# A change to a kernel

A Trainium2 kernel in raw Bass. Each change is traced through the code before it is run; then its result is given, and at the end why.

## The inputs

From the reference program:

~~~python
kernel_name = 'mk_conv_preact_d4_conv_nhwc32_db3b4f'
~~~

The reference program's inputs, by name, type and shape:

~~~text
x: float32 [16, 224, 224, 32]
L0_conv_W: float32 [32, 2]
L0_conv_b: float32 [2]
L1_conv_W: float32 [4, 3, 3, 32, 32]
L1_conv_b: float32 [4, 32]
L2_conv_R_real: float32 [32, 32, 32, 32]
L2_conv_R_imag: float32 [32, 32, 32, 32]
L2_conv_W: float32 [32, 32]
L2_conv_b: float32 [32]
L3_conv_R_real: float32 [32, 32, 32, 32]
L3_conv_R_imag: float32 [32, 32, 32, 32]
L3_conv_W: float32 [32, 32]
L3_conv_b: float32 [32]
~~~

## The kernel

This version passes the check below. Parts that the changes do not touch are left out, as marked.

~~~python
import concourse.bass as bass
from concourse import mybir
from contextlib import ExitStack
import numpy as np
f32 = mybir.dt.float32
bf16 = mybir.dt.bfloat16
i32 = mybir.dt.int32
ALU = mybir.AluOpType
ACT = mybir.ActivationFunctionType
AX = mybir.AxisListType
SIZE = 224
C = 32
P = 128
HR = SIZE // 2
QG = P // C
NBLK = SIZE // QG
BANK = 512
MODES = 32
KP = 2 * MODES
MAXOFF = 28
EPS = 1e-5
NPIX = SIZE * SIZE // QG
RP = SIZE + 4
# ... lines 24 to 26 left out
def constants():
    r = np.arange(SIZE, dtype=np.float64)
    n = np.arange(MODES, dtype=np.float64)
    root = np.sqrt(1.0 / SIZE)
    ang = 2 * np.pi * np.outer(n, r) / SIZE
    wave = np.stack([np.cos(ang), -np.sin(ang)]) * root
    dct = np.cos(np.pi * (r[None, :] + 0.5) * n[:, None] / SIZE)
    dct *= np.where(n == 0, root, np.sqrt(2.0 / SIZE))[:, None]
    dctj = dct.reshape(MODES, 2, HR).transpose(2, 1, 0)
    fwd = wave.reshape(2, 2, 16, SIZE).transpose(1, 0, 2, 3).reshape(KP, SIZE)
# ... lines 37 to 44 left out
    inv = (wave * np.where(n == 0, 1.0, 2.0)[:, None]).reshape(KP, SIZE)
# ... lines 46 to 50 left out
    rows = np.zeros((QG, 32, 2, KP))
    for i in range(QG):
        for l in range(32):
            rows[i, l, 0] = wave.reshape(KP, SIZE)[:, QG * l + i]
            if l >= SKIP:
                rows[i, l, 1] = wave.reshape(KP, SIZE)[:, QG * (SECOND + l) + i]
    cols = np.zeros((2, 2, 32, 4, 2, MODES))
    for pair in range(4):
        for side in range(2 if pair < 3 else 1):
            for part in range(2):
                q0 = 64 * pair + 32 * side
                cols[side, part, :, pair, part] = dct[:, q0:q0 + 32].T
# ... lines 63 to 66 left out
    out = {
        "k_fwdr": fwdr.reshape(64, 4, KP), "k_dctj": dctj, "k_dcti": np.tile(dct, (4, 1)),
        "k_invs": np.tile(invs.reshape(KP, 2, P), (2, 1, 1)), "k_rowf": rows.reshape(P, 2, KP),
# ... lines 70 to 84 left out
    def __exit__(self, *failed):
        if failed[0] is None:
            self.nc.clear_and_free_semaphores(self.made)
            self.nc.all_engine_barrier()
def load_constants(nc, sb, tag, names):
    out = {}
    with Semaphores(nc) as sems, nc.Block() as block:
        const_loaded = sems.new(tag + "const_loaded")
        for key, (src, shape) in names.items():
            out[key] = sb(tag + key, shape, f32)
        @block.sync
        def _(sp):
            for key, (src, shape) in names.items():
                sp.dma_start(out[key][:], src).then_inc(const_loaded, 16)
            sp.wait_ge(const_loaded, 16 * len(names))
    return out
def shift_conv_forward(nc, NB, x, w1, b1, w0, b0, con, statm, xpad, x2s, spec):
    ctx = ExitStack()
    with Semaphores(nc) as sems, ctx:
        def sb(name, shape, dt=f32):
            return ctx.enter_context(nc.sbuf_tensor("A_" + name, shape, dt))
        def sem(name):
            return sems.new("A_" + name)
        CHQ = 28
        TILES = 16
# ... lines 110 to 125 stand in the diff
        rowspec = sb("rowspec", [P, NSPEC, BANK])
        colpart = sb("colpart", [64, BANK])
        junk = sb("junk", [P, TN], bf16)
        xsum = sb("xsum", [P, TILES])
        xsq = sb("xsq", [P, TILES])
        nx = sb("nx", [P, 1])
        addsum = sb("addsum", [P, TILES])
        convsum = [sb(f"convsum{i}", [P, UNITS]) for i in range(3)]
        convsq = [sb(f"convsq{i}", [P, UNITS]) for i in range(3)]
        mv = sb("mv", [P, 2])
        sm = sb("sm", [P, 32])
        lin = sb("lin", [P, 2])
        rm = sb("rm", [P, 8])
        cm = sb("cm", [P, MAXOFF])
        rmask = sb("rmask", [P, 8 * CHQ], bf16)
        cmask = sb("cmask", [P, 2 * CHQ], bf16)
        nbias = sb("nbias", [P, 1])
        nmean = sb("nmean", [P, 1])
        cbias = [sb(f"cbias{i}", [P, 1]) for i in range(3)]
        m1 = sb("m1", [P, 1])
        nk = [sb(f"nk{i}", [P, 1]) for i in range(3)]
        offi = sb("offi", [P, 2], i32)
        wsc = sb("wsc", [C, 2])
        specout = rowspec[:, 0, :]
        early = image[2]
# ... lines 151 to 155 left out
        cfull = sb("cfull", [P, 3, P], bf16)
        cedge = sb("cedge", [P, 3, C], bf16)
# ... lines 158 to 164 left out
        aps = [ctx.enter_context(nc.psum_tensor(f"A_aps{i}", [P, BANK], f32)) for i in range(2)]
        vps = ctx.enter_context(nc.psum_tensor("A_vps", [P, BANK], f32))
# ... lines 167 to 179 left out
        sign_full = sem("sign_full")
# ... lines 181 to 196 left out
        step = sem("step")
# ... lines 198 to 208 left out
        def x_at(k):
            return k + S_BY[[k < by for by in X_BY].index(True) - 1]
        def s_at(k, has_x):
            return k + (X_BY[[k < by for by in S_BY].index(True)] if has_x else 0)
# ... lines 213 to 218 left out
        def junk_place(has_v, has_x):
            place = {}
            for s in range(SLOTS):
                if has_v and 1 <= s <= UNITS:
                    place["y", s - 1] = len(place)
                for k in x_tiles(s) if has_x else ():
                    for op in x_ops(k):
                        place[op] = len(place)
            return place
        PLACE = {(v, h): junk_place(v, h) for v in (True, False) for h in (True, False)}
        STEADY = 2 * TILES + UNITS
        def junk_x(b, op):
            if isinstance(b, int) and b <= 1:
                return 2 * TILES * b + PLACE[False, True][op]
            return 4 * TILES + STEADY * (b - 2) + PLACE[True, True][op]
        def junk_y(b, n):
            if isinstance(b, int) and b >= NB - 2:
                return 4 * TILES + STEADY * (NB - 2) + UNITS * (b - NB + 2) + n
            return 4 * TILES + STEADY * b + PLACE[True, True]["y", n]
        def ring_base(b):
            if isinstance(b, int) and b == 0:
                return 0
            return 36 * b - 8
        def ring_o(b, n, half):
            if isinstance(b, int) and b == 0:
                return 2 * n + half
            return 4 + half if n == 0 else 8 + 2 * n + half
        def ring_t(k):
# ... lines 247 to 252 stand in the diff
            return lps(q)[:, lo:hi, 2 * CHQ * ch:2 * CHQ * (ch + 1)]
        @block.sync
        def _(sp):
            sp.wait_ge(setup, 1)
            for g in range(SIZE * C // BANK):
                sp.dma_start(xpad[0:29].rearrange("r q c -> r (q c)")[:, g * BANK:(g + 1) * BANK],
                             zrow).then_inc(pad_done, 16)
            sp.dma_start(xpad[29:29 + P].rearrange("r q c -> r (q c)"),
                         x[0, 0:P].rearrange("r q c -> r (q c)")).then_inc(pad_done, 16)
            def load(flat, k, slot):
                rows = flat.rearrange("(l f) c -> l (f c)", l=32)
                for i in range(QG):
                    first = i * SIZE + (k % 8) * CHQ
                    sp.dma_start(rin[slot][32 * i:32 * i + 32, :],
                                 rows[:, first * C:(first + CHQ) * C]).then_inc(in_full[slot], 16)
            def load_x(b, k, slot):
                load(x_pix[bass.ds(b * (SIZE * SIZE) + (k // 8) * (QG * SECOND * SIZE), P * SIZE), :], k, slot)
            def load_shifted(b, k, slot, back):
                if isinstance(b, int) and b == 0 and k < 8:
                    load(pad_pix[bass.ds(29 * SIZE - back, P * SIZE), :], k, slot)
                else:
                    load(x_pix[bass.ds(b * (SIZE * SIZE) + (k // 8) * (QG * SECOND * SIZE) - back, P * SIZE), :], k, slot)
            def store_spec(b):
                sp.wait_ge(spec_sb, b + 1)
                sp.sem_inc(off_seen, 1)
# ... lines 278 to 288 left out
            sp.wait_ge(pad_done, 16 * (SIZE * C // BANK + 1))
            def body(b, has_x, has_tail):
                back = None
                for s in range(SLOTS):
# ... lines 293 to 296 left out
                    for k in s_tiles(s):
                        if k == 0:
# ... lines 299 to 302 left out
                            back = dy * SIZE + dx
# ... lines 304 to 314 left out
            body(NB - 3, True, True)
            body(NB - 2, False, True)
            store_spec(NB - 2)
            store_spec(NB - 1)
            sp.wait_ge(spec_stored, 8 * 16 * NB)
        @block.tensor
        def _(pe):
            pe.wait_ge(setup, 2)
            nc.tensor.matmul(mps[:, 0:1], wtap[0:C, :, :], mones[0:C, :], start=True, stop=False)
            nc.tensor.matmul(mps[:, 0:1], braw[:, :, :], ones[0:4, 0:1], start=False, stop=True).then_inc(mean_out, 1)
            def ring_item(seq):
                if not isinstance(seq, int) or seq >= 2:
                    pe.wait_ge(a_copied, seq - 1)
            def average(k, mats):
                pe.wait_ge(mean_in, k)
                for out, lhs, rhs in mats:
                    last = nc.tensor.matmul(out, lhs, rhs, start=True, stop=True)
                last.then_inc(mean_out, 1)
            def statistics(b, i):
                k = 4 * (b + 1) + i
                if i == 1:
                    average(k, [(mps[:, 2:3], con["k_pair"][:], mv[:, 0:1]), (mps[:, 3:4], con["k_same"][:], mv[:, 0:1])])
                elif i == 2:
                    average(k, [(mps[:, 4:5], con["k_pair"][:], sm[:, 2:3])])
                elif i == 3:
# ... lines 340 to 371 stand in the diff
                edges(0, 1)
                whole(0, 1)
                whole(1, 1)
                edges(1, 0)
                whole(0, 2)
                whole(1, 2).then_inc(conv_full, 1)
            def turn_back(b, q, n):
                pe.wait_ge(conv_added, UNITS * b + n + 1)
                for half in range(2):
                    seq = ring_base(b) + ring_o(b, n, half)
                    ring_item(seq)
                    for l in range(4):
                        first = (2 * n + l // 2) * LPN + 2 * HR * half
                        last = nc.tensor.transpose(aps[half][0:HR, l * P:(l + 1) * P],
                                                   image[q][:, first:first + 2 * HR].rearrange("p (j s) -> p s j", s=2)[:, l % 2, :], con["k_ident"][:])
                    last.then_inc(a_full, 1)
            def forward_cols(b, q, p):
                if p == 0:
                    if not isinstance(b, int) or b > 0:
                        pe.wait_ge(spec_sb, b)
                elif p % 2 == 0:
                    pe.wait_ge(rowspec_full, b * NSPEC + p // 2)
                pe.wait_ge(a_copied, ring_base(b) + ring_o(b, 2 * p + 1, 1) + 1)
                for half in range(2):
                    for G in (2 * p, 2 * p + 1):
                        g = G % 4
                        last = nc.tensor.matmul(vps[32 * g:32 * g + 32, :], con["k_dctj"][:, half, :],
                                                tout[G % OUTS][:, half, :], start=(half == 0), stop=(half == 1),
                                                skip_group_check=True)
                last.then_inc(tout_read, 1)
            rs = rowspec[:, :, :].rearrange("p n (r c) -> p (n r) c", c=C)
            def turn_spec(b, k, seq):
# ... lines 404 to 407 left out
                for j in range(4):
                    last = nc.tensor.transpose(aps[k % 2][0:64, j * P:(j + 1) * P], rs[:, :, 16 * (k % 2) + 4 * (k // 2) + j], con["k_ident"][:])
                last.then_inc(a_full, 1)
            def forward_rows(b, k, seq):
# ... lines 412 to 414 left out
                side = slice(64 * (k % 2), 64 * (k % 2) + 64)
                for g in range(4):
                    last = nc.tensor.matmul(vps[side, P * (k // 2):P * (k // 2 + 1)], con["k_fwdr"][:, g, :], cols[:, g],
                                            start=(g == 0), stop=(g == 3), skip_group_check=True)
                last.then_inc(spec_full if k == 7 else col_read, 1)
# ... lines 420 to 427 left out
            def body(b, q, has_v, has_s, has_x, has_tail):
                for s in range(SLOTS):
                    if has_v and s < UNITS:
# ... lines 431 to 433 left out
                    if has_v and 1 <= s <= UNITS:
# ... lines 435 to 452 left out
        def _(act):
# ... lines 454 to 482 left out
            def store(b, q, g):
                act.wait_ge(conv_added, UNITS * b + 2 * g + 2)
                cols = slice(4 * LPN * g, 4 * LPN * (g + 1))
                act.dma_start(x2s[bass.ds(b, 1)].rearrange("o p m -> (o p) m")[:, cols], image[q][:, cols]).then_inc(stored[q], 16)
            def copy_rows(b, n):
# ... lines 488 to 490 left out
                rows = P if n < NSPEC - 1 else 64
                nc.scalar.activation(rowspec[0:rows, n, :], vps[0:rows, :], ACT.Copy).then_inc(rowspec_full, 1)
# ... lines 493 to 502 left out
            def square(b, q, n):
                if n == 0:
                    act.wait_ge(nk_ready, b + 1)
                act.wait_ge(conv_added, UNITS * b + n + 1)
                junk_free(junk_y(b, n))
                nc.scalar.activation(junk[:], image[q][:, 2 * LPN * n:2 * LPN * (n + 1)], ACT.Square,
# ... lines 509 to 512 left out
            def lower(b, q):
                act.wait_ge(fix_ready, b + 2)
                for strip in (image[q][:, 0:4 * LPN], lps(q)[:, 4:28, 0:2 * CHQ]):
                    last = nc.scalar.activation(strip, strip, ACT.Identity, bias=nbias[:])
                last.then_inc(fixed, 1)
# ... lines 518 to 521 left out
            def body(b, q, has_v, has_s, has_x, has_tail):
                for s in range(SLOTS):
                    if has_tail and s == 0:
                        copy_rows(b - 1, NSPEC - 1)
                    if has_v and 1 <= s <= UNITS:
# ... lines 527 to 534 left out
                    if has_v and 1 <= s <= UNITS:
# ... lines 536 to 559 left out
        def _(dve):
            at = {"base": 0, "n": 0}
            def link(ins):
                at["n"] += 1
                ins.then_inc(step, 1)
                dve.wait_ge(step, at["base"] + at["n"])
            nc.vector.memset(zrow, 0.0).then_inc(setup, 1)
            dve.wait_ge(wload, 16 * 7)
            link(nc.vector.tensor_scalar(wraw, wraw, 0.0, None, ALU.is_ge))
            link(nc.vector.tensor_tensor(wraw[:, 0:2], wraw[:, 0:2], wraw[:, 2:4], ALU.add))
            link(nc.vector.tensor_tensor(wsum, wraw[:, 0], wraw[:, 1], ALU.add))
            link(nc.vector.tensor_scalar(wsum, wsum, 2.0, -4.0, ALU.mult, ALU.add))
# ... lines 572 to 577 left out
            nc.vector.memset(cfull[:], 0.0)
            nc.vector.memset(cedge[:], 0.0)
            nc.vector.memset(rowspec[64:128, NSPEC - 1, :], 0.0)
            link(nc.vector.memset(sign[0][:], 1.0))
            link(nc.vector.memset(sign[1][:], 1.0))
            w4 = wsum[:, :, :].rearrange("p (h w) c -> p h w c", w=3)
            for i in range(QG):
                rows = slice(32 * i, 32 * i + 32)
                for o in range(max(0, i - 1), min(QG, i + 2)):
                    nc.vector.tensor_copy(cfull[rows, :, 32 * o:32 * o + 32], w4[rows, i - o + 1, :, :])
            nc.vector.tensor_copy(cedge[96:128, :, :], w4[96:128, 0, :, :])
            nc.vector.tensor_copy(cedge[0:32, :, :], w4[0:32, 2, :, :]).then_inc(setup, 1)
            dve.wait_ge(mean_out, 1)
            link(nc.vector.tensor_copy(bias[:], mps[:, 0:1]))
            def guess(b):
                dve.wait_ge(junk_done, junk_x(b, ("sum", 0)) + 1)
                nc.vector.tensor_scalar(nx[:], xsum[:, 0:1], -1.0 / TN, None, ALU.mult).then_inc(nx_ready, 1)
            def statistics(b, i, q):
                if i == 0:
# ... lines 597 to 599 left out
                    nc.vector.tensor_scalar(mv[:, 0:1], sm[:, 26:27], 1.0 / NPIX, None, ALU.mult)
                    link(nc.vector.tensor_scalar(sm[:, 28:29], sm[:, 26:27], 1.0 / NPIX, nx[:], ALU.mult, ALU.add))
                    link(nc.vector.tensor_tensor(sm[:, 29:30], sm[:, 28:29], sm[:, 28:29], ALU.mult))
                    link(nc.vector.scalar_tensor_tensor(out=mv[:, 1:2], in0=sm[:, 27:28], scalar=1.0 / NPIX, in1=sm[:, 29:30],
                                                        op0=ALU.mult, op1=ALU.subtract))
# ... lines 605 to 607 left out
                if i == 1:
                    link(nc.vector.tensor_copy(sm[:, 0:2], mps[:, 2:4]))
                    link(nc.vector.tensor_tensor(sm[:, 10:11], mv[:, 0:1], sm[:, 0:1], ALU.subtract))
                    link(nc.vector.scalar_tensor_tensor(out=sm[:, 2:3], in0=sm[:, 10:11], scalar=sm[:, 10:11], in1=mv[:, 1:2],
                                                        op0=ALU.mult, op1=ALU.add))
                    dve.sem_inc(mean_in, 1)
                if i == 2:
# ... lines 615 to 618 left out
                    link(nc.vector.scalar_tensor_tensor(out=lin[:, 1:2], in0=sm[:, 0:1], scalar=-1.0,
                                                        in1=lin[:, 0:1], op0=ALU.mult, op1=ALU.mult))
                    nc.vector.tensor_scalar(nmean[:], sm[:, 0:1], -1.0, None, ALU.mult)
                    nc.vector.tensor_tensor(nbias[:], sm[:, 0:1], lin[:, 0:1], ALU.mult).then_inc(fix_ready, 1)
                    link(nc.vector.scalar_tensor_tensor(out=sm[:, 11:12], in0=sm[:, 1:2], scalar=sm[:, 0:1],
                                                        in1=lin[:, 0:1], op0=ALU.subtract, op1=ALU.mult))
                    link(nc.vector.tensor_scalar(wsc[:], w0s[:], sm[0:C, 11:12], None, ALU.mult))
                    dve.sem_inc(mean_in, 1)
                if i == 3:
# ... lines 628 to 638 left out
                    link(nc.vector.tensor_scalar(rm[:], con["k_cols"][:], sm[:, 18:19], None, ALU.is_ge))
                    link(nc.vector.tensor_scalar(cm[:], con["k_rows"][:], sm[:, 19:20], None, ALU.is_ge))
# ... lines 641 to 644 left out
            def turn_x(q, k, slot, loaded):
                t, ch = divmod(k, 8)
                dve.wait_ge(in_full[slot], loaded)
                nc.vector.transpose(turned_view(image[q], SECOND * t, ch * CHQ, CHQ),
                                    flat_view(rin[slot][:, :])).then_inc(tile_turned, 1)
            def add_shifted(b, q, k, at_tile):
                t, ch = divmod(k, 8)
                if k == 0:
                    dve.wait_ge(fixed, b + 2)
                if k > 0 or not isinstance(b, int) or b >= 0:
                    dve.wait_ge(shift_added, TILES * (b + 1) + k)
                dve.wait_ge(in_full[at_tile % RING], tile_loaded(b, at_tile))
                nc.vector.transpose(moved[:, :].rearrange("p (l q s) -> p q l s", q=CHQ, s=2),
                                    flat_view(rin[at_tile % RING][:, :])).then_inc(tile_turned, 1)
                dve.wait_ge(tile_turned, tile_no(b, at_tile) + 1)
                m = moved[:, :].rearrange("p (l f) -> p l f", f=2 * CHQ)
                lo = 0 if t == 0 else 4
                if ch == 0:
                    link(nc.vector.scalar_tensor_tensor(out=m[:, lo:16, :], in0=m[:, lo:16, :], scalar=nmean[:],
                                                        in1=cmask[:].unsqueeze(1).to_broadcast([P, 16 - lo, 2 * CHQ]),
                                                        op0=ALU.add, op1=ALU.mult))
                    if t == 0:
                        link(nc.vector.tensor_tensor(moved[:, 0:8 * CHQ], moved[:, 0:8 * CHQ], rmask[:], ALU.mult))
                elif t == 0:
                    link(nc.vector.scalar_tensor_tensor(out=moved[:, 0:8 * CHQ], in0=moved[:, 0:8 * CHQ], scalar=nmean[:],
                                                        in1=rmask[:], op0=ALU.add, op1=ALU.mult))
                dst = tile_view(q, k)
# ... lines 672 to 679 stand in the diff
            def center(b):
                dve.wait_ge(shift_added, TILES * (b + 2))
                link(nc.vector.tensor_reduce(sm[:, 8:9], addsum[:], AX.X, ALU.add))
                dve.sem_inc(mean_in, 1)
            def centered(b, q):
                dve.wait_ge(mean_out, 4 * (b + 1) + 5)
                link(nc.vector.tensor_scalar(m1[:], mps[:, 8:9], 1.0 / NPIX, None, ALU.mult))
# ... lines 687 to 700 stand in the diff
                link(nc.vector.tensor_reduce(sm[:, 20:21], convsum[q][:], AX.X, ALU.add))
                link(nc.vector.tensor_reduce(sm[:, 21:22], convsq[q][:], AX.X, ALU.add))
                mean = statm[:, bass.ds(b, 1), 0:1].rearrange("p o s -> p (o s)")
                var = statm[:, bass.ds(b, 1), 1:2].rearrange("p o s -> p (o s)")
                link(nc.vector.tensor_scalar(sm[:, 22:23], sm[:, 20:21], 1.0 / NPIX, None, ALU.mult))
                nc.vector.tensor_copy(mean, sm[:, 22:23])
                link(nc.vector.tensor_scalar(sm[:, 23:24], sm[:, 22:23], nk[q][:], None, ALU.add))
                link(nc.vector.tensor_tensor(sm[:, 24:25], sm[:, 23:24], sm[:, 23:24], ALU.mult))
                link(nc.vector.scalar_tensor_tensor(out=sm[:, 25:26], in0=sm[:, 21:22], scalar=1.0 / NPIX, in1=sm[:, 24:25],
                                                    op0=ALU.mult, op1=ALU.subtract))
                nc.vector.tensor_copy(var, sm[:, 25:26])
            for k in range(TILES):
                if k >= 8:
                    dve.wait_ge(junk_done, junk_x(0, ("square", k - 8)) + 1)
                turn_x(0, k, k % RING, 64 * (k // RING + 1))
                if k == 2:
                    guess(0)
            for i in range(4):
                statistics(-1, i, 0)
            def body(b, q, third, has_v, has_s, has_x, has_tail):
                nxt, far = (q + 1) % 3, (q + 2) % 3
                for s in range(SLOTS):
                    if has_v and s < UNITS:
                        add_conv(b, q, s)
                    if has_tail and s == 3:
# ... lines 726 to 728 left out
                    for k in x_tiles(s) if has_x else ():
                        if k == 0 and has_tail:
                            dve.wait_ge(stored[far], 16 * GROUPS * (third + 1))
                            dve.wait_ge(junk_done, junk_y(b - 1, UNITS - 1) + 1)
                            dve.wait_ge(a_copied, ring_base(b))
                        if k == 3:
                            guess(b + 2)
                        if k >= 8:
                            dve.wait_ge(junk_done, junk_x(b + 2, ("square", k - 8)) + 1)
                        turn_x(far, k, x_at(k) % RING, tile_loaded(b, x_at(k)))
                    for k in s_tiles(s) if has_s else ():
                        add_shifted(b, nxt, k, s_at(k, has_x))
                    if has_s and s == 12:
                        center(b)
                    if has_s and s == 13:
                        centered(b, nxt)
                        if has_v:
                            dve.wait_ge(conv_full, UNITS * (b + 1))
                        signs(nxt, 0)
                    if has_x and s == 13:
                        statistics(b + 1, 0, far)
                    if has_x and s == 14:
                        statistics(b + 1, 1, far)
                    if has_x and s == 15:
                        statistics(b + 1, 2, far)
# ... lines 754 to 760 stand in the diff
                    at["base"], at["n"] = start + (3 * i + k) * PER, 0
                    body(3 * i + 1 + k, (1 + k) % 3, i, True, True, True, True)
                    assert at["n"] == PER, at["n"]
            at["base"], at["n"] = start + (NB - 4) * PER, 0
            body(NB - 3, (NB - 3) % 3, (NB - 4) // 3, True, True, True, True)
            body(NB - 2, (NB - 2) % 3, (NB - 3) // 3, True, True, False, True)
            body(NB - 1, (NB - 1) % 3, (NB - 2) // 3, True, False, False, True)
            image_statistics(NB - 1, (NB - 1) % 3)
        @block.gpsimd
        def _(pool):
            for g in range(QG):
                pool.dma_start(wraw[32 * g:32 * g + 32, :, :, :],
                               w1.rearrange("m h w i o -> i m (h w) o")).then_inc(wload, 16)
            pool.dma_start(braw[:, :, :], b1[:, None, :].to_broadcast([4, QG, C])).then_inc(wload, 16)
            pool.dma_start(w0s[:], w0).then_inc(wload, 16)
            pool.dma_start(b0s[:], b0[None, :].to_broadcast([P, 2])).then_inc(wload, 16)
def mix_modes(nc, NB, rre, rim, wt, bb, con, statm, gscale, spec, mixed, tag):
    ctx = ExitStack()
    with Semaphores(nc) as sems, ctx:
        def sb(name, shape, dt=f32):
            return ctx.enter_context(nc.sbuf_tensor("M" + tag + name, shape, dt))
        def sem(name):
            return sems.new("M" + tag + name)
        CH = 4
        CHUNKS = 16 // CH
        CM = CH * MODES
        WB = 3
# ... lines 788 to 796 left out
        ps = [ctx.enter_context(nc.psum_tensor(f"M{tag}ps{i}", [P, BANK], f32)) for i in range(4)]
# ... lines 798 to 808 left out
        step = sem("step")
# ... lines 810 to 816 left out
        def _(sp):
            def load_weights(k):
                for high in range(2):
                    for po, src in enumerate((rre, rim)):
                        rows = src[:, :, 16 * high + CH * k:16 * high + CH * (k + 1), :]
                        sp.dma_start(wmode[k % WB][64 * high:64 * high + 32, 32 * po:32 * po + 32, :],
                                     rows.rearrange("i j a b -> j i (a b)")).then_inc(w_full[k % WB], 16)
# ... lines 824 to 840 left out
        def _(pe):
# ... lines 842 to 850 left out
            for k in range(CHUNKS):
# ... lines 852 to 855 left out
                for a in range(CH):
                    if n >= 4:
                        pe.wait_ge(prod_copied, n - 3)
                    for bl in range(16):
                        for w in range(2):
                            local = a * MODES + 16 * w + bl
                            last = nc.tensor.matmul(ps[n % 4][64 * w:64 * w + 64, bl * 2 * NB:(bl + 1) * 2 * NB],
                                                    wmode[k % WB][:, :, local], moving[:, k * CM + local, :],
                                                    start=True, stop=True, skip_group_check=True)
                    last.then_inc(prod_full, 1)
# ... lines 866 to 870 left out
        def _(act):
# ... lines 872 to 875 left out
            def same_rows(k):
                act.wait_ge(w_full[k % WB], w_loaded(k))
                for high in range(2):
                    g = 64 * high
                    last = nc.scalar.activation(wmode[k % WB][g + 32:g + 64, 32:64, :], wmode[k % WB][g:g + 32, 0:32, :],
                                                ACT.Copy)
                last.then_inc(w_same, 1)
            for k in range(WB):
                same_rows(k)
            for n in range(CHUNKS * CH):
# ... lines 886 to 888 left out
                dst = raw[:, :, :].rearrange("p i (b h a) -> p b h i a", h=2, a=16)[:, :, :, :, n]
                for high in range(2):
                    last = nc.scalar.activation(
                        dst[:, :, high, :],
                        ps[n % 4][:, 0:32 * NB].rearrange("p (b h i) -> p b h i", h=2, i=NB)[:, :, high, :], ACT.Copy)
                last.then_inc(prod_copied, 1)
# ... lines 895 to 897 left out
        def _(dve):
            at = [0]
            def link(ins):
                at[0] += 1
                ins.then_inc(step, 1)
                dve.wait_ge(step, at[0])
            def neg_rows(k):
                dve.wait_ge(w_full[k % WB], w_loaded(k))
                for high in range(2):
                    g = 64 * high
                    last = nc.vector.tensor_scalar(wmode[k % WB][g + 32:g + 64, 0:32, :], wmode[k % WB][g:g + 32, 32:64, :],
                                                   -1.0, None, ALU.mult)
                last.then_inc(w_neg, 1)
# ... lines 911 to 916 left out
            link(nc.vector.tensor_tensor(work[:, 0, :], work[:, 0, :], work[:, 0, :], ALU.mult))
# ... lines 918 to 924 left out
            link(nc.vector.scalar_tensor_tensor(out=work[:, 1, :], in0=work[:, 5, :], scalar=-1.0, in1=gscale[:],
                                                op0=ALU.mult, op1=ALU.mult))
# ... lines 927 to 929 left out
            for k in range(CHUNKS):
                for high in range(2):
                    rows = slice(64 * high, 64 * high + 64)
                    link(nc.vector.tensor_tensor(moving[rows, CM * k:CM * (k + 1), high * NB:(high + 1) * NB],
                                                 raw[rows, :, CM * k:CM * (k + 1)].rearrange("p b m -> p m b"),
                                                 gscale[rows, :].unsqueeze(1).to_broadcast([64, CM, NB]), ALU.mult))
                if k == 0:
                    link(nc.vector.scalar_tensor_tensor(out=moving[0:32, 0, 0:NB], in0=work[0:32, 1, :], scalar=float(SIZE),
                                                        in1=moving[0:32, 0, 0:NB], op0=ALU.mult, op1=ALU.add))
# ... lines 939 to 942 left out
            link(nc.vector.tensor_scalar(wb[:], sps[0:C, 2 * NB:3 * NB], bcol[:], float(SIZE), ALU.add, ALU.mult))
# ... lines 944 to 948 left out
def turned_view(t, j0, q0, wide):
    return t[:, j0 * SIZE:(j0 + 32) * SIZE].rearrange("p (l q s) -> p q l s", q=SIZE, s=2)[:, q0:q0 + wide, :, :]
def flat_view(t):
    return t.rearrange("p (q l s) -> p q l s", l=C // 2, s=2)
def block_columns(t, lane, s):
    return t[:, lane, s * SIZE:(s + 1) * SIZE]
def third_layer(nc, NB, tag, wt, con, gscale, mixed, src, dst, statm, spec):
    ctx = ExitStack()
    with Semaphores(nc) as sems, ctx:
        def sb(name, shape, dt=f32):
            return ctx.enter_context(nc.sbuf_tensor(tag + name, shape, dt))
# ... lines 960 to 965 left out
        EVN = 4 * SIZE
# ... lines 967 to 991 left out
        step = sem("step")
# ... lines 993 to 995 left out
        for k in range(GROUPS):
            PLACES += [("add", 2 * k), ("add", 2 * k + 1),
                       ("rows", k) if k < 4 else (("cols", 0), ("inv", 0), ("inv", 1))[k - 4]]
        PLACE = {what: at for at, what in enumerate(PLACES)}
# ... lines 1000 to 1003 left out
        for b_ in range(NB):
            for at_, what_ in enumerate(PLACES):
# ... lines 1006 to 1023 left out
        def _(sp):
            def load_mixed(b, par):
                sp.dma_start(vbuf[par][:], mixed[bass.ds(b, 1)].rearrange("o p m -> (o p) m")).then_inc(v_full[par], 16)
            def load(b, par, k):
                cols = slice(2 * EVN * k, 2 * EVN * (k + 1))
# ... lines 1029 to 1033 left out
            def body(b, par, first, last_image):
                if not first and not last_image:
# ... lines 1036 to 1045 left out
                if not first:
# ... lines 1047 to 1060 left out
        def _(pe):
# ... lines 1062 to 1066 left out
            def small_inverse(par, t, bank):
                for w in range(2):
                    last = nc.tensor.matmul(bank[:, w, :], con["k_invs"][64 * w:64 * w + 64, t, :],
                                            vbuf[par][64 * w:64 * w + 64, :], start=True, stop=True, skip_group_check=True)
                last.then_inc(slot_full, 1)
            def forward_rows(b, p, bank):
                pe.wait_ge(rout_full, b * 2 * POUT + 2 * p + 2)
                sides = 2 if p < 3 else 1
                for hq in range(2):
                    for t in range(2):
                        for side in range(sides):
                            q0 = (32 * side + 16 * hq) * C
                            last = nc.tensor.matmul(bank[64 * side:64 * side + 64, hq, :], con["k_rowf"][:, t, :],
                                                    rout[p % 2][:, t, q0:q0 + BANK], start=(t == 0), stop=(t == 1),
                                                    skip_group_check=True)
                last.then_inc(slot_full, 1)
            def forward_cols(bank, turned):
                pe.wait_ge(slot_taken, turned + 1)
                for p in range(POUT):
                    k = P if p < 3 else 64
                    for h in range(2):
                        last = nc.tensor.matmul(bank[64 * h:64 * h + 64, 0, :], con["k_colf"][0:k, p, :],
                                                gbuf[p][0:k, BANK * h:BANK * h + BANK], start=(p == 0), stop=(p == POUT - 1),
                                                skip_group_check=True)
                last.then_inc(slot_full, 1)
# ... lines 1092 to 1094 left out
            def body(b, par, first, last_image):
                for k in range(GROUPS):
# ... lines 1097 to 1099 left out
                    for lane in range(4):
# ... lines 1101 to 1103 left out
                        nc.tensor.matmul(slot(par, ("add", e))[:, lane % 2, 0:2 * SIZE], wnorm[par][:],
                                         im[par][:, EVN * e:EVN * (e + 1)].rearrange("p (m s) -> p s m", s=2)[:, lane % 2, :],
                                         start=True, stop=False, skip_group_check=True)
                    for s in range(2):
# ... lines 1108 to 1110 left out
                        for lane in range(4):
                            rows = slice(32 * lane, 32 * lane + 32)
                            bank = slot(par, ("add", 2 * k + lane // 2))
                            last = nc.tensor.matmul(block_columns(bank, lane % 2, s),
                                                    ubuf[par][rows, t, QG * m:QG * m + QG, :],
                                                    con["k_dcti"][rows, :], start=False, stop=(s == 1), skip_group_check=True)
                            if s == 1 and lane % 2 == 1:
                                last.then_inc(slot_full, 1)
                    if not first and k < 4:
                        forward_rows(b - 1, k, slot_free(b, par, ("rows", k)))
                    if not first and k == 4:
                        forward_cols(slot_free(b, par, ("cols", 0)), number(b, ("rows", 3)))
# ... lines 1123 to 1140 left out
        def _(act):
            def store(b, par, k):
                cols = slice(2 * EVN * k, 2 * EVN * (k + 1))
                act.dma_start(dst[bass.ds(b, 1)].rearrange("o p m -> (o p) m")[:, cols],
                              im[par][:, cols]).then_inc(stored[par], 16)
            def body(b, par, first):
                for e in range(EV):
# ... lines 1148 to 1150 left out
                    if not first or e >= 2:
# ... lines 1152 to 1164 left out
        def _(dve):
            at = {"base": 0, "n": 0}
            def link(ins):
                at["n"] += 1
                ins.then_inc(step, 1)
                dve.wait_ge(step, at["base"] + at["n"])
# ... lines 1171 to 1173 left out
            def scale_weights(b, par):
                col = gscale[:, b:b + 1] if isinstance(b, int) else gscale[:, bass.ds(b, 1)]
                nc.vector.tensor_scalar(wnorm[par][:], wblk[:], col, None, ALU.mult).then_inc(w_ready, 1)
# ... lines 1177 to 1195 left out
            def add(b, par, e):
# ... lines 1197 to 1199 left out
                nc.vector.scalar_tensor_tensor(out=here, in0=slot(par, ("add", e))[:, :, 0:2 * SIZE], scalar=0.0, in1=here,
                                               op0=ALU.max, op1=ALU.add,
                                               accum_out=sums[par][:, e:e + 1]).then_inc(slot_taken, 1)
                if e == 0:
                    dve.wait_ge(slot_taken, n + 1)
                    nc.vector.tensor_scalar(nk[par][:], sums[par][:, 0:1], -1.0 / EVN, None, ALU.mult).then_inc(nk_ready, 1)
            def statistics(b, par):
# ... lines 1207 to 1212 left out
                nc.vector.tensor_scalar(mean, sm[:, 0:1], 1.0 / NPIX, None, ALU.mult)
                link(nc.vector.tensor_scalar(sm[:, 2:3], sm[:, 0:1], 1.0 / NPIX, nk[par][:], ALU.mult, ALU.add))
                link(nc.vector.tensor_tensor(sm[:, 3:4], sm[:, 2:3], sm[:, 2:3], ALU.mult))
                link(nc.vector.scalar_tensor_tensor(out=var, in0=sm[:, 1:2], scalar=1.0 / NPIX, in1=sm[:, 3:4],
                                                    op0=ALU.mult, op1=ALU.subtract))
# ... lines 1218 to 1220 left out
            def body(b, par, first, last_image):
                def numbered(what):
                    return number(b, what), slot(par, what)
                if not first:
                    turn_out(b - 1, 1 - par, 0, 0)
                    turn_out(b - 1, 1 - par, 0, 1)
                for e in range(EV):
                    add(b, par, e)
                    if not first:
# ... lines 1230 to 1244 left out
                    if not first:
                        if e in (1, 3, 5, 7):
                            turn_rows(e // 2, *numbered(("rows", e // 2)))
# ... lines 1248 to 1267 left out
def last_layer(nc, NB, tag, wt, con, gscale, mixed, src, dst):
    ctx = ExitStack()
    with Semaphores(nc) as sems, ctx:
        def sb(name, shape, dt=f32):
            return ctx.enter_context(nc.sbuf_tensor(tag + name, shape, dt))
# ... lines 1273 to 1276 left out
        EVN = 4 * SIZE
        GRP = 8 * SIZE
        PIECEQ = 64
        PIECES = 4
        OUTS = 2 * PIECES
        FREED = SECOND // 8
        im = [sb(f"im{i}", [P, NPIX]) for i in range(2)]
        rout = [sb(f"rout{i}", [P, PIECEQ * C]) for i in range(PIECES)]
# ... lines 1285 to 1295 left out
        stored = [sem(f"stored{i}") for i in range(PIECES)]
# ... lines 1297 to 1308 left out
        def _(sp):
# ... lines 1310 to 1318 left out
            def body(b, par):
# ... lines 1320 to 1324 left out
                for k in range(GROUPS):
                    if k == 0:
                        sp.wait_ge(rout_full, OUTS * b + PIECES)
# ... lines 1328 to 1336 left out
        def _(pe):
# ... lines 1338 to 1344 left out
            def small_inverse(par, t, bank):
                for w in range(2):
                    last = nc.tensor.matmul(bank[:, w, :], con["k_invs"][64 * w:64 * w + 64, t, :],
                                            vbuf[par][64 * w:64 * w + 64, :], start=True, stop=True, skip_group_check=True)
                last.then_inc(slot_full, 1)
# ... lines 1350 to 1352 left out
            def body(b, par, last_image):
                pe.wait_ge(w_ready, b + 1)
                for k in range(GROUPS):
                    pe.wait_ge(in_full[par][k], (b - par) * 8 + 16)
                    for lane in range(4):
# ... lines 1358 to 1360 left out
                        nc.tensor.matmul(slot(add_place(e))[:, lane % 2, 0:2 * SIZE], wnorm[par][:],
                                         im[par][:, EVN * e:EVN * (e + 1)].rearrange("p (m s) -> p s m", s=2)[:, lane % 2, :],
                                         start=True, stop=False, skip_group_check=True)
                    for s in range(2):
# ... lines 1365 to 1367 left out
                        for lane in range(4):
                            rows = slice(32 * lane, 32 * lane + 32)
                            bank = slot(add_place(2 * k + lane // 2))
                            last = nc.tensor.matmul(block_columns(bank, lane % 2, s),
                                                    ubuf[par][rows, t, QG * m:QG * m + QG, :],
                                                    con["k_dcti"][rows, :], start=False, stop=(s == 1), skip_group_check=True)
                            if s == 1 and lane % 2 == 1:
                                last.then_inc(slot_full, 1)
# ... lines 1376 to 1387 left out
        def _(act):
            def store(b, t, p):
                act.wait_ge(rout_full, OUTS * b + PIECES * t + p + 1)
                wide, low = (PIECEQ if p < 3 else 32) * C, SKIP * t
                rows = dst[bass.ds(b, 1), P * t:P if t == 0 else SIZE].rearrange("o (l i) q c -> i (o l) (q c)", i=QG)
                for i in range(QG):
                    act.dma_start(rows[i][:, p * PIECEQ * C:p * PIECEQ * C + wide],
                                  rout[p][32 * i + low:32 * i + 32, 0:wide]).then_inc(stored[p], 16)
            with act.Fori(0, NB) as b:
                for t in range(2):
                    for p in range(PIECES):
                        store(b, t, p)
            for p in range(PIECES):
                act.wait_ge(stored[p], NB * 2 * QG * 16)
        @block.vector
        def _(dve):
# ... lines 1404 to 1406 left out
            def scale_weights(b, par):
                col = gscale[:, b:b + 1] if isinstance(b, int) else gscale[:, bass.ds(b, 1)]
                nc.vector.tensor_scalar(wnorm[par][:], wblk[:], col, None, ALU.mult).then_inc(w_ready, 1)
# ... lines 1410 to 1421 left out
            def add(b, par, e):
                dve.wait_ge(slot_full, number(b, add_place(e)) + 1)
                here = im[par][:, EVN * e:EVN * (e + 1)].rearrange("p (m s) -> p s m", s=2)
                nc.vector.scalar_tensor_tensor(out=here, in0=slot(add_place(e))[:, :, 0:2 * SIZE], scalar=0.0, in1=here,
# ... lines 1426 to 1429 left out
            def body(b, par, first, last_image):
                for e in range(EV):
                    add(b, par, e)
                    if e % 2 == 0 and e < 8 and not first:
# ... lines 1434 to 1449 left out
            for p in range(PIECES):
# ... lines 1451 to 1456 left out
def program(nc, ins, consts, out):
    NB = ins["x"].shape[0]
    ctx = ExitStack()
    with ctx:
        def sb(name, shape, dt):
            return ctx.enter_context(nc.sbuf_tensor(name, shape, dt))
        statm = sb("statm", [P, NB, 2], f32)
        gscale = sb("gscale", [P, NB], f32)
        xpad = nc.dram_tensor("xpad", [29 + P, SIZE, C], f32).ap()
# ... lines 1466 to 1469 left out
        def phase(tag, names, run):
            with ExitStack() as inner:
                con = load_constants(nc, lambda n, s, d: inner.enter_context(nc.sbuf_tensor(n, s, d)), tag,
# ... lines 1473 to 1477 left out
        for layer, tag, src, dst, last in (("L2_conv_", "B_", x2s, x3s, False), ("L3_conv_", "C_", x3s, out, True)):
# ... lines 1479 to 1481 left out
            phase("i" + tag, ["k_invs", "k_dcti"] + ([] if last else ["k_rowf", "k_colf"]),
                  lambda con: last_layer(nc, NB, tag, ins[layer + "W"], con, gscale, mixed, src, dst) if last else
                  third_layer(nc, NB, tag, ins[layer + "W"], con, gscale, mixed, src, dst, statm, spec))
# ... lines 1485 to 1503 left out
~~~

## The check

Each version is built for the chip and then run in the instruction-level simulator with its race detector on. The run must end, and the outputs must be finite and agree with the reference within bounds. A version can fail by a data race, a semaphore race, a deadlock, NaN or inf, wrong values, a read of memory that it has not written, or a refusal by the build. The simulator fills memory that was never written with NaN and refuses most reads of bytes that still belong to an earlier tile.

## Change 1, to the kernel above

~~~diff
--- before.py
+++ after.py
@@ -110,16 +110,16 @@
         UNITS = 14
         SLOTS = UNITS + 2
         LPN = 2 * SIZE
-        LPW = 2 * (SIZE + 2)
+        LW = SIZE + 4
         RING = 4
         OUTS = 2
-        CHL = 7
+        PIECES = (0, 4, 7, 11, 14)
         GROUPS = UNITS // 2
         PAIRS = UNITS // 2
         NSPEC = 4
         TN = 16 * 2 * CHQ
         image = [sb(f"image{i}", [P, NPIX]) for i in range(3)]
-        sign = [sb(f"sign{i}", [P, (CHL + 2) * LPW + 8], bf16) for i in range(2)]
+        sign = [sb(f"sign{i}", [P, (rows + 2) * LW], bf16) for i, rows in enumerate((16, 12))]
         rin = [sb(f"rin{i}", [P, CHQ * C]) for i in range(RING)]
         moved = sb("moved", [P, TN])
         tout = [sb(f"tout{i}", [HR, 2, BANK]) for i in range(OUTS)]
@@ -247,6 +247,9 @@
             return k if k < 4 else k + 2
         def lps(q):
             return image[q].rearrange("p (l f) -> p l f", f=LPN)
+        sg = [piece[:].rearrange("p (l f) -> p l f", f=LW) for piece in sign]
+        def piece_of(n):
+            return [n < last for last in PIECES[1:]].index(True)
         def tile_view(q, k):
             t, ch = divmod(k, 8)
             lo, hi = (0, 16) if t == 0 else (16, 28)
@@ -340,32 +343,25 @@
                     average(k, [(mps[:, 6:8], ones[0:C, :], wsc[:])])
                 else:
                     average(k, [(mps[:, 8:9], con["k_pair"][:], sm[:, 8:9])])
-            def straight(lp, tap):
-                first = (lp % CHL + 1) * LPW + 2 * tap
-                return sign[lp // CHL % 2][:, first:first + LPN]
-            def above(lp, tap):
-                first = (lp % CHL) * LPW + 2 * tap + 1
-                part = sign[lp // CHL % 2][96:128, first:first + 2 * (LPW - 1)]
-                return part.rearrange("p (s f) -> p s f", s=2)[:, :, 0:LPN:2]
-            def below(lp, tap):
-                first = (lp % CHL + 1) * LPW + 2 * tap + 1
-                part = sign[lp // CHL % 2][0:32, first:first + 2 * (LPW - 1)]
-                return part.rearrange("p (s f) -> p s f", s=2)[:, :, 0:LPN:2]
+            def lines(n, s, part, step, tap):
+                c = piece_of(n)
+                first = 4 * (n - PIECES[c]) + s + 1 + step
+                return sg[c % 2][part, first:first + 3:2, 1 + tap:1 + tap + SIZE]
             def conv(b, n):
-                pe.wait_ge(sign_full, 4 * b + min((2 * n + 2) // CHL, 3) + 1)
+                pe.wait_ge(sign_full, 4 * b + piece_of(n) + 1)
                 if not isinstance(b, int) or b > 0 or n >= 2:
                     pe.wait_ge(conv_added, UNITS * b + n - 1)
                 banks = cps[n % 2]
                 top, bottom = slice(96, 128), slice(0, 32)
-                def whole(u, tap):
-                    return nc.tensor.matmul(banks[:, u, 0:LPN], cfull[:, tap, :], straight(2 * n + u, tap),
+                def whole(s, tap):
+                    return nc.tensor.matmul(banks[:, s, 0:LPN], cfull[:, tap, :], lines(n, s, slice(0, P), 0, tap),
                                             start=(tap == 0), stop=(tap == 2), skip_group_check=True)
-                def edges(u_top, u_bottom):
+                def edges(s_top, s_bottom):
                     for tap in range(3):
-                        nc.tensor.matmul(banks[bottom, u_top, 0:LPN].rearrange("p (j s) -> p s j", s=2), cedge[top, tap, :],
-                                         above(2 * n + u_top, tap), start=False, stop=False, skip_group_check=True)
-                        nc.tensor.matmul(banks[top, u_bottom, 0:LPN].rearrange("p (j s) -> p s j", s=2), cedge[bottom, tap, :],
-                                         below(2 * n + u_bottom, tap), start=False, stop=False,
+                        nc.tensor.matmul(banks[bottom, s_top, 0:LPN], cedge[top, tap, :],
+                                         lines(n, s_top, top, -1, tap), start=False, stop=False, skip_group_check=True)
+                        nc.tensor.matmul(banks[top, s_bottom, 0:LPN], cedge[bottom, tap, :],
+                                         lines(n, s_bottom, bottom, 1, tap), start=False, stop=False,
                                          skip_group_check=True)
                 whole(0, 0)
                 whole(1, 0)
@@ -672,8 +668,10 @@
                 nc.vector.scalar_tensor_tensor(out=dst, in0=m[:, lo:16, :], scalar=lin[:, 0:1], in1=dst, op0=ALU.mult,
                                                op1=ALU.add, accum_out=addsum[:, k:k + 1]).then_inc(shift_added, 1)
             def add_conv(b, q, n):
+                if n + 1 in PIECES[1:4]:
+                    dve.wait_ge(sign_full, 4 * b + piece_of(n + 1) + 1)
                 dve.wait_ge(conv_full, UNITS * b + n + 1)
-                dst = image[q][:, 2 * LPN * n:2 * LPN * (n + 1)].rearrange("p (l f) -> p l f", f=LPN)
+                dst = image[q][:, 2 * LPN * n:2 * LPN * (n + 1)].rearrange("p (f s) -> p s f", s=2)
                 nc.vector.scalar_tensor_tensor(out=dst, in0=cps[n % 2][:, :, 0:LPN], scalar=cbias[q][:], in1=dst,
                                                op0=ALU.add, op1=ALU.add,
                                                accum_out=convsum[q][:, n:n + 1]).then_inc(conv_added, 1)
@@ -687,14 +685,17 @@
                 nc.vector.scalar_tensor_tensor(out=nk[q][:], in0=m1[:], scalar=-1.0, in1=cbias[q][:],
                                                op0=ALU.mult, op1=ALU.subtract).then_inc(nk_ready, 1)
             def signs(q, c):
-                rows = sign[c % 2][:, 0:(CHL + 2) * LPW].rearrange("p (l f) -> p l f", f=LPW)
-                lo, hi = max(CHL * c - 1, 0), min(CHL * c + CHL + 1, 2 * UNITS)
-                if c == 0:
-                    link(nc.vector.memset(rows[:, 0, 2:2 + LPN], 1.0))
-                if c == 3:
-                    link(nc.vector.memset(rows[:, CHL + 1, 2:2 + LPN], 1.0))
-                nc.vector.tensor_scalar(rows[:, lo - CHL * c + 1:hi - CHL * c + 1, 2:2 + LPN], lps(q)[:, lo:hi, :], m1[:], 2.0,
-                                        ALU.is_ge, ALU.mult).then_inc(sign_full, 1)
+                rows, lines = sg[c % 2], lps(q).rearrange("p l (j s) -> p l s j", s=2)
+                lo, hi = 2 * PIECES[c], 2 * PIECES[c + 1]
+                for edge, lp, s in ((0, lo - 1, 1), (2 * (hi - lo) + 1, hi, 0)):
+                    if 0 <= lp < 2 * UNITS:
+                        nc.vector.tensor_scalar(rows[:, edge, 2:2 + SIZE], lines[:, lp, s, :], m1[:], 2.0, ALU.is_ge, ALU.mult)
+                    else:
+                        nc.vector.memset(rows[:, edge, 2:2 + SIZE], 1.0)
+                for s in range(2):
+                    last = nc.vector.tensor_scalar(rows[:, 1 + s:1 + s + 2 * (hi - lo):2, 2:2 + SIZE], lines[:, lo:hi, s, :],
+                                                   m1[:], 2.0, ALU.is_ge, ALU.mult)
+                last.then_inc(sign_full, 1)
             def image_statistics(b, q):
                 dve.wait_ge(conv_added, (b + 1) * UNITS)
                 dve.wait_ge(junk_done, junk_y(b, UNITS - 1) + 1)
@@ -754,7 +755,7 @@
                         statistics(b + 1, 3, far)
             body(-1, 2, None, False, True, True, False)
             body(0, 0, None, True, True, True, False)
-            PER = 43
+            PER = 41
             start = at["n"]
             with dve.Fori(0, (NB - 4) // 3) as i:
                 for k in range(3):
~~~

### Trace

1. Hunks in order.
 - a) LPW and CHL go; LW = 228 and PIECES = (0, 4, 7, 11, 14) arrive. `sign[0]` is 18 lines of 228 bf16, `sign[1]` 14 lines.
 - b) `sg` line views and `piece_of`.
 - c) PE `lines`, `conv`, `whole`, `edges`: sign reads, `cps` bank index, `sign_full` wait.
 - d) DVE `add_conv`: a new `sign_full` wait, new `dst` view.
 - e) DVE `signs`: edge lines, two strided writes, no links.
 - f) PER 43 to 41.

2. Sizes. Before, each sign buffer held 9·452+8 = 4076 bf16, or 8152 bytes, 16304 in all. Now 18·228·2 = 8208 and 14·228·2 = 6384, 14592 in all. Space shrinks. Pieces span 4, 3, 4, 3 units, so 16, 12, 16, 12 lines; c % 2 picks the 18-line buffer for c = 0, 2 and the 14-line one for c = 1, 3. Each fits with its two edge lines.

3. Write indices in `signs`.
 - c = 0: lo, hi = 0, 8. Edge 0 has lp -1, so memset 1.0; edge 17 takes lp 8, s 0. s = 0 writes `1:17:2` (8 lines), s = 1 writes `2:18:2` (2 to 16).
 - c = 1: lo, hi = 8, 14; edge 0 takes lp 7 s 1, edge 13 takes lp 14 s 0; s = 1 writes `2:14:2`, six lines.
 - c = 2: 14 to 22, edges lp 13 and lp 22.
 - c = 3: 22 to 28, edge 0 is lp 21, edge 13 is lp 28, so memset.
 Source `lines[:, lo:hi, s, :]` is [P, 8 or 6, 224], matching the destination. The edge memset is repeated each image, so data left by c = 2 in row 0, or by c = 1 in row 13, is replaced.

4. Read indices. first = 4(n − PIECES[c]) + s + 1 + step, slice first:first+3:2, two lines.
 - n = 0, s = 0, step −1: rows 0, 2.
 - n = 3, s = 1, step 1: first 15, rows 15 and 17, bound 18.
 - n = 6 (c = 1): first 11, rows 11 and 13, bound 14.
 - n = 13 (c = 3): 4·2+3 = 11, same.
 Columns: tap 0 reads 1..224, tap 2 reads 3..226; data lies in 2..225. Are columns 1 and 226 written? `nc.vector.memset(sign[0][:], 1.0)` and its twin cover every byte before setup reaches 2, and `signs` never writes those columns. The pad is 1.0, the midpoint of the 0/2 coding, as before. An odd bf16 start is legal: the Trainium skill's SBUF page asks only for element alignment.

5. Geometry. An image row is 4l+i with l = 2·lp+s. The row above group 0 is group 3 of line l−1; `edges` reads `top` with step −1 into `bottom`. The row below group 3 is group 0 of line l+1; `bottom` with step 1 into `top`. Bank s now holds line s of lps 2n and 2n+1, flattened (u, j) to 448 columns, below 512. `add_conv` views 896 elements as "(f s) -> s f": f = 224u+j, address 448u+2j+s, which is exactly the image layout. The values and the sum agree.

6. PSUM groups. whole(0,0) and whole(1,0) start banks 0 and 1 over all quadrants; edges accumulate with start False; whole(s,2) stops. Edge matmuls come after both starts, so no bits are cleared mid-group. Order of edges(0,1), edges(1,0) gives each bank both its top and bottom contributions. The new operand is a 3-D moving view [K, 2, 224] against a 2-D output [M, 448]: 448 elements each way. Dims after the partition are ordinary steps, so the hardware form is legal; whether the builder wants equal rank is not printed. The old edges had equal rank on both sides. This remains a small risk.

7. Does the looser PE wait suffice? conv(n) waits 4b+piece_of(n)+1. Units 0..3 read only `sign[0]`, including its edge row 17; units 4..6 only `sign[1]`. Each piece is self-contained, so its own count is enough. The old wait asked for 2 at n = 3, 3 at n = 6, 4 at n = 10; the new one asks for them at n = 4, 7, 11.

8. That loosening drops an indirect order: add_conv(3) overwrites lps 6 and 7, while signs(1) needs lp 7 unconvolved. The new lines `if n + 1 in PIECES[1:4]: dve.wait_ge(sign_full, 4 * b + piece_of(n + 1) + 1)` demand 2 before add_conv(3), 3 before add_conv(6) (lp 13), 4 before add_conv(10) (lp 21). Those are precisely the edges read. The upper edges, lps 8, 14, 22, belong to units 4, 7, 11, whose convs wait for the next piece and so for the previous one too.

9. Can DVE wait on itself for ever? The calls of signs(q, 1..3) are in left-out lines. The printed old waits fix their place: old conv(3) needed signs(1), and add_conv(3) on DVE needs conv(3), so signs(1) stood before add_conv(3) in the DVE stream. Likewise signs(2) before add_conv(6) through old conv(6), and signs(3) before add_conv(10). The calls are unchanged, so each self-wait meets an earlier increment. No cycle.

10. Buffer reuse. signs(2) overwrites `sign[0]`: old readers ran to lp 6, unit 3; new readers are also units 0..3. signs(3) overwrites `sign[1]`: old last reader lp 13, unit 6; new last reader also unit 6. Whatever conv_full ordering the calls have still covers the same last unit. signs(nxt, 0) follows `dve.wait_ge(conv_full, UNITS * (b + 1))`, which also frees `sign[1]` for the next signs(1).

11. Completion. Only the last tensor_scalar increments sign_full, with two edge writes and one interior write before it. The Trainium skill's TensorE page calls VectorE strict FIFO; its VectorE page warns that this does not make same-engine read-after-write safe. Here no DVE instruction reads sign, and the four writes touch disjoint rows. The reader is PE, waiting on the last instruction's completion; the setup copies into `cfull` use the same single increment. `m1` was linked in `centered`, so its scalar read is ordered. Its next write comes at s = 13, after add_conv(10) waited for signs(3).

12. Links. `signs` lost one link for c = 0 and one for c = 3; each steady body contains both once. 43 − 2 = 41, and no link was added, so `assert at["n"] == PER` holds and the step bases agree.

13. Left-out lines could still name CHL or LPW; none printed does.

14. Weighing. Indices, layout, counts and reuse all close. The riskiest new access is signs(1), (2), (3) reading the last line of the previous piece while add_conv rewrites it in place; the added sign_full wait closes it. What remains is the builder's view of the mixed-rank matmul. The forecast is that the version passes.

Verdict before the run: it passes the check (chance of passing: 84 in 100).

### Result

The version passed the check. It also gave the right result on a Trainium2 chip.

## Why change 1 passed

A near version failed with a data race:

~~~text
RaceCondition: Single-core race (core 0)
WRITE(A_image2) without proper synchronization with prior op READ(A_image2) which is DVE instruction #1956, but this WRITE is only synchronized with DVE instructions through #1955.
Prior Instruction I-14202 : DVE TensorScalarPtr out=[dt.bfloat16@A_sign1_set+2:[[3192, 128], [1, 224]]] in=[dt.float32@A_image2_set+3137:[[12544, 128], [2, 224]], dt.float32@A_m1_set:[[1, 128], [1, 1]], 2] op0=AluOpType.is_ge reverse0=False op1=AluOpType.mult reverse1=False apply_transpose=False is_tensor_scalar_addr=False is_scalar_tensor_tensor=False is_tensor_tensor_scan=False negate_second_output=False 
[cut]
~~~

From that version to this one:

~~~diff
--- before.py
+++ after.py
@@ -669,4 +669,6 @@
                                                op1=ALU.add, accum_out=addsum[:, k:k + 1]).then_inc(shift_added, 1)
             def add_conv(b, q, n):
+                if n + 1 in PIECES[1:4]:
+                    dve.wait_ge(sign_full, 4 * b + piece_of(n + 1) + 1)
                 dve.wait_ge(conv_full, UNITS * b + n + 1)
                 dst = image[q][:, 2 * LPN * n:2 * LPN * (n + 1)].rearrange("p (f s) -> p s f", s=2)
~~~

The easiest place to break is the in-place image. `signs(q, 1)` fills its first edge line from `lines[:, lp, s, :]` with lp 7, s 1, and `add_conv(b, q, 3)` rewrites lps 6 and 7.

In the old kernel, conv(3) waited for `sign_full` 4b+2. So `conv_full` for unit 3 also carried the completion of signs(1). The new `pe.wait_ge(sign_full, 4 * b + piece_of(n) + 1)` asks only 4b+1 at n = 3, so that indirect order is gone.

`if n + 1 in PIECES[1:4]` puts it back. It makes DVE wait for 4b+2, 4b+3 and 4b+4 before add_conv(3), (6) and (10), the units that hold lps 7, 13 and 21.

The near version lacks just those two lines. The prior read in its message is at A_image2+3137 = 7·448 + 1, written to A_sign1+2: lp 7, s 1, edge row 0 of signs(1). The writer is cut from the message; it is likely add_conv(3), whose range 2688 to 3583 covers the address.

With add_conv(3) as the writer, the message shows the deciding rule: the race detector wants a synchronised completion between a DVE read and a later DVE write of the same bytes, and queue order does not count. The skill's VectorE page warns of this for read-after-write only. `last.then_inc(sign_full, 1)` sits on the last of four DVE instructions, so the wait covers the edge read too.

The trace in hindsight. The forecast was right. Step 8 decided it: it found the lost indirect order, named add_conv(3), (6) and (10) with lps 7, 13 and 21, and quoted the line that restores it. The near version's message confirms the lp 7 case.

Recounted: the old waits reach 2, 3, 4 at n = 3, 6, 10 and the new ones at n = 4, 7, 11.

Steps 9 and 10 lean on left-out calls of `signs`. Step 9 infers their place soundly from the old waits; step 10 takes their buffer-free waits as given. The passing result closes both for the simulator, along with step 6's doubt about the [K, 2, 224] moving view against a 2-D output and step 13's about left-out names.

To carry over. When a consumer's semaphore wait is loosened because its buffer became self-contained, check which in-place overwrites relied on the old wait through that consumer, including a read and a later write on the same VectorE queue.
